# A change to a kernel

A Trainium2 kernel in raw Bass. Each change is traced through the code before it is run; then its result is given, and at the end why.

## The inputs

From the reference program:

~~~python
kernel_name = 'mk_adj_ffn_d1_adj_r2_ae7d67'
~~~

The reference program's inputs, by name, type and shape:

~~~text
x: float32 [16, 512, 128]
adj: int32 [16, 512, 512]
L0_gnn_W_msg: float32 [128, 128]
L0_gnn_W_upd: float32 [128, 128]
L0_gnn_bias: float32 [128]
L0_ffn_Wr: float32 [128, 8]
L0_ffn_br: float32 [8]
L0_ffn_ln_g: float32 [8, 128]
L0_ffn_ln_b: float32 [8, 128]
L0_ffn_W1: float32 [8, 128, 512]
L0_ffn_b1: float32 [8, 512]
L0_ffn_W2: float32 [8, 512, 128]
L0_ffn_b2: float32 [8, 128]
~~~

## The kernel

This version passes the check below. Parts that the changes do not touch are left out, as marked.

~~~python
import concourse.bass as bass
from concourse import mybir
from contextlib import ExitStack
def graph_then_experts_kernel(nc, x, adj, W_msg, W_upd, bias, Wr, br, ln_g, ln_b, W1, b1, W2, b2, out):
    fp32, fp16, i32, u32 = mybir.dt.float32, mybir.dt.float16, mybir.dt.int32, mybir.dt.uint32
    ALU = mybir.AluOpType
    ACT = mybir.ActivationFunctionType
    AX = mybir.AxisListType.X
    P = 128
    B, N, D = x.shape
    E, _, HID = W1.shape
    K = 2
    T = N // P
    C = HID // P
    NODES = B * N
    H = B // 2
    Q = 2 * T
    ROWS = 512
    SUB = ROWS // P
    REGION = NODES + ROWS
    TILES = K * NODES // ROWS + E - 1
    SPARE = E * REGION
    RW = D + 1
    EARLY = 5
    NOWHERE = 1 << 20
    EPS = 1e-5
    WSCALE = 64.0
    FAR = 3e38
    rows = nc.dram_tensor("expert_rows", [SPARE + ROWS, RW], fp32, kind="Internal").ap()
    results = nc.dram_tensor("expert_results", [K * NODES, D], fp32, kind="Internal").ap()
    ctx = ExitStack()
    with ctx:
        def sb(name, shape, dt=fp32):
            return ctx.enter_context(nc.sbuf_tensor(name, shape, dt))
        def pb(name, shape, dt=fp32):
            return ctx.enter_context(nc.psum_tensor(name, shape, dt))
        def sem(name):
            return ctx.enter_context(nc.semaphore(name))
# ... lines 39 to 58 left out
        Wrl = sb("Wrl", [D, E], fp16)
        W1h = sb("W1h", [D, E * HID], fp16)
        W1l = sb("W1l", [D, E * HID], fp16)
        W2h = sb("W2h", [P, E * C * D], fp16)
        W2l = sb("W2l", [P, E * C * D], fp16)
        gb_rows = sb("gb_rows", [2 * E, D])
        b1_rows = sb("b1_rows", [E * C, P])
# ... lines 66 to 70 left out
        adj_int = [sb(f"adj_int{g}", [P, T, N], i32) for g in range(2)]
        adj16 = [[sb(f"adj16_{q}{g}", [P, T, N], fp16) for g in range(2)] for q in range(2)]
        xn = sb("xn", [P, Q, D])
        xnT = sb("xnT", [D, 2 * N])
# ... lines 75 to 124 left out
        past = sb("past", [1, TILES, E])
        moved = sb("moved", [1, TILES, E])
        t_expert = sb("t_expert", [1, TILES])
        t_row = sb("t_row", [1, TILES])
        tile_expert = sb("tile_expert", [1, TILES], i32)
        tile_row = sb("tile_row", [1, TILES], i32)
        before = sb("before", [1, H, E])
        own = sb("own", [1, EARLY, E])
        limit = sb("limit", [1, EARLY])
        short = sb("short", [1, EARLY, H - 1, E])
        own_short = sb("own_short", [1, EARLY, H - 1, E])
        more = sb("more", [1, EARLY, H - 1])
        needed = sb("needed", [1, 2, EARLY])
        pads_part = sb("pads_part", [1, EARLY])
        needed_pads = sb("needed_pads", [1, EARLY], i32)
        needed_rows = sb("needed_rows", [1, 2, EARLY], i32)
        W1_raw = [adj_int[i][:, :, :].bitcast(fp32) for i in range(2)]
        W2_raw = [adj16[i // 2][i % 2][:, :, :].rearrange("p t n -> p (t n)").bitcast(fp32).rearrange("p (a d) -> p a d", d=D)
                  for i in range(4)]
        tin = [sb(f"tin{q}", [P, SUB, RW]) for q in range(2)]
        result_row = sb("result_row", [P, TILES, SUB], u32)
        tin16 = [tin[q][:, :, :].bitcast(fp16) for q in range(2)]
        tT = [sb(f"tT{q}", [D, 2, ROWS], fp16) for q in range(2)]
        gel = [adj_int[q][:, :, :].bitcast(fp32) for q in range(2)]
        gelh, gell = [adj16[q][0] for q in range(2)], [adj16[q][1] for q in range(2)]
        y = [sb(f"y{q}", [P, SUB, D]) for q in range(2)]
        send_to = [sb(f"send_to{q}", [P, SUB], u32) for q in range(2)]
        weight = sb("weight", [P, K, B * T])
        ex = sb("ex", [P, B * T])
        ex1 = sb("ex1", [P, B * T])
        yk = [[adj16[q][k][:, :, :].rearrange("p t n -> p (t n)").bitcast(fp32).rearrange("p (t d) -> p t d", t=Q)
               for k in range(K)] for q in range(2)]
        second = [gel[q][:, 0:2, :].rearrange("p a (t d) -> p (a t) d", t=T) for q in range(2)]
        total = [gel[q][:, 2:4, :].rearrange("p a (t d) -> p (a t) d", t=T) for q in range(2)]
        first = [xn, summed]
        bank = [pb(f"bank{i}", [P, 512]) for i in range(8)]
        ps_sum, ps_msg = bank[0:2], bank[2:4]
        ps_upd, ps_xnT, ps_rowT, ps_small = bank[4:8]
        ps_logit = ps_small[:, 0:Q * E]
        ps_rank = ps_small[:, Q * E:2 * Q * E]
        ps_placed = ps_small[:, 2 * Q * E:2 * Q * E + E]
        ps_deg = ps_small[:, 256:256 + Q]
        ps_gains, ps_hb = ps_upd[:, 0:64], ps_upd[:, 64:64 + E * C]
        ps_h = [bank[c][:, :] for c in range(C)]
        ps_tT = [bank[4 + q][:, :].bitcast(fp16) for q in range(2)]
        ps_y = bank[6:8]
        names = """x_in0 x_in1 adj_in0 adj_in1 msg_w_in const_in gains_in w1_in w2_in
            const_id0 const_id const_id16 wr_high wr_low bias_high bias_low const_tri0 const_tri const_pool const_dve
            bnA levelA gap_sqA dvarA sdA rsA shiftA xn xnT_ps xnT msg_ps upd_ps msg_high msg_low upd adj16
            sum_ps degm degr degw summed x2 bnB levelB gap_sqB dvarB sdB rsB half_out dvar2 sd2 rs2 rsBoth row32 row_high row_low
            rowT_ps rowT row_copied0 row_copied1 logit_ps lg0 lg lg2 member rank_ps pos picked dest free_row
            top1 hit1 key1 chosen1 onehot1 top2 hit2 key2 chosen2 onehot2 scattered0 scattered1
            gbT_ps gain offset b1T hb_ps h_bias w1h w1l w2h w2l
            cnt over ntile prod tile_end jump past texp t_expert moved t_row0 t_row1 table free_int own short own_short more needed needed_rows
            first_pads pads held
            tin0 tin1 tT_ps tT result_row h_ps gel gelh gell y_ps y sent0 sent1
            ex ex1 wt0 weight yk0 yk1 second first total stored0 stored1""".split()
        s = {n: sem(n) for n in names}
        const_loads = [(Wu_sb[:, :], W_upd),
                       (bias_row[:, :], bias.rearrange("(a n) -> a n", a=1)), (Wr_sb[:, :], Wr),
                       (br_all[:, :], br.rearrange("(a n) -> a n", a=1).broadcast_to([P, E]))]
        gain_loads = [(gb_rows[0:E, :], ln_g), (gb_rows[E:2 * E, :], ln_b),
                      (b1_rows[:, :], b1.rearrange("e (c p) -> (e c) p", p=P)),
                      (b2_all[:, :, :], b2.rearrange("(a e) d -> a e d", a=1).broadcast_to([P, E, D]))]
        block = ctx.enter_context(nc.Block())
        def pair_steps(eng, step):
            for n in range(4):
                step(n, n % 2)
            with eng.Fori(4, H - 1, 2) as n:
                step(n, 0)
                step(n + 1, 1)
            for n in (H, H + 1, H + 2):
                step(n, n % 2)
        def tile_steps(eng, step):
            for n in range(4):
                step(n, n % 2)
            with eng.Fori(4, TILES - 2, 2) as n:
                step(n, 0)
                step(n + 1, 1)
            for n in (TILES - 1, TILES, TILES + 1):
                step(n, n % 2)
        def sum_steps(eng, step):
            step(0, 0)
            step(1, 1)
            with eng.Fori(2, H - 1, 2) as p:
                step(p, 0)
                step(p + 1, 1)
        def has(n, lag, count=H):
            return not isinstance(n, int) or 0 <= n - lag < count
        def later(n, least):
            return not isinstance(n, int) or n >= least
        def loaded(eng, name, n, q, each=16):
            eng.wait_ge(s[f"{name}{q}"], each * (n // 2 + 1) if isinstance(n, int) else (n - q) * (each // 2) + each)
        def scattered(p, q):
            return 16 * K * Q * (p // 2) if isinstance(p, int) else (p - q - 1) * (8 * K * Q) + 8 * K * Q
        def at(n):
            return slice(n, n + 1) if isinstance(n, int) else bass.ds(n, 1)
        def pair_of(p):
            return slice(2 * p, 2 * p + 2) if isinstance(p, int) else bass.ds(2 * p, 2)
        def pair_x2(p, g=None):
            part = slice(0, Q) if g is None else slice(g * T, (g + 1) * T)
            return x2[:, at(p), part, :].rearrange("p o t d -> p (o t) d")
        def block_x2(p, t):
            return x2[:, at(p), t, :].rearrange("p o d -> p (o d)")
        def region_part(start):
            return rows[bass.ds(start, ROWS), :].rearrange("(p s) w -> p s w", p=P)
        def graph(tensor, b):
            return tensor[at(b)]
        @block.sync
        def _(sp):
            def load_x(n, q):
                sp.dma_start(x2[:, at(n), :, :].rearrange("p o t d -> p (o t) d"),
                             x[pair_of(n)].rearrange("g (t p) d -> p (g t) d", p=P)).then_inc(s[f"x_in{q}"], 16)
            load_x(0, 0)
            load_x(1, 1)
            def load_gains():
                for dst, src in gain_loads:
                    sp.dma_start(dst, src).then_inc(s["gains_in"], 16)
                sp.wait_ge(s["const_pool"], 1)
                sp.dma_start(region_part(SPARE), pad_rows[:, :, :]).then_inc(s["pads"], 16)
            def load_first_weights():
                sp.wait_ge(s["adj16"], B)
                for i in range(2):
                    sp.dma_start(W1_raw[i], W1.rearrange("e d h -> d e h")[:, 4 * i:4 * i + 4, :]).then_inc(s["w1_in"], 16)
            def load_second_weights():
                sp.wait_ge(s["sum_ps"], H)
                for i in range(4):
                    sp.dma_start(W2_raw[i], W2.rearrange("e (c h) d -> h (e c) d", h=P)[:, 2 * C * i:2 * C * (i + 1), :])\
                        .then_inc(s["w2_in"], 16)
            def step(n, q):
                if isinstance(n, int) and n == 3:
                    load_gains()
                if isinstance(n, int) and n == H:
                    load_first_weights()
                if isinstance(n, int) and n == H + 1:
                    load_second_weights()
                if has(n, 0):
                    if later(n, 2):
                        sp.wait_ge(s["dvarA"], n - 1)
                        load_x(n, q)
                    if not later(n, 1):
                        sp.wait_ge(s["const_in"], 16 * len(const_loads))
                    for g in range(2):
                        if later(n, 1):
                            sp.wait_ge(s["adj16"], 2 * n + g - 1)
                        sp.dma_start(adj_int[g][:, :, :], adj[at(2 * n + g)].rearrange("o (t p) n -> p (o t) n", p=P))\
                            .then_inc(s[f"adj_in{g}"], 16)
                if has(n, 3):
                    p, r = n - 3, 1 - q
                    made, through = 2 * p + 2, scattered(p, r)
                    sp.wait_ge(s["row_low"], made)
                    if later(p, 2):
                        sp.wait_ge(s[f"scattered{r}"], through)
                    for k in range(K):
                        sp.dma_start(row[r][:, k, :, 0:D], parts[:, :, :].bitcast(fp32)).then_inc(s[f"row_copied{r}"], 16)
            pair_steps(sp, step)
            sp.wait_ge(s["free_int"], 1)
            start = sp.value_load(free_int[0:1, 0:1], min_val=0, max_val=NODES)
            sp.dma_start(region_part(start), pad_rows[:, :, :]).then_inc(s["first_pads"], 16)
            sp.wait_ge(s["table"], 1)
            sp.wait_ge(s["needed_rows"], 1)
            def load_tile(t, q, counts=()):
                start = sp.value_load(tile_row[0:1, at(t)], min_val=0, max_val=SPARE)
                if counts:
                    sp.wait_ge(s["first_pads"], 16)
                for name, count in zip(("scattered0", "scattered1", "pads"), counts):
                    sp.wait_ge(s[name], count)
                if later(t, 2):
                    sp.wait_ge(s["tT_ps"], t - 1)
                    sp.wait_ge(s["result_row"], t - 1)
                sp.dma_start(tin[q][:, :, :], region_part(start)).then_inc(s[f"tin{q}"], 16)
            for t in range(EARLY):
                most = 16 * K * Q * (H // 2)
                counts = [sp.value_load(needed_rows[0:1, q, t:t + 1], min_val=16 * K * Q, max_val=most) for q in range(2)]
                counts.append(sp.value_load(needed_pads[0:1, t:t + 1], min_val=16, max_val=16 * E))
                load_tile(t, t % 2, counts)
            sp.wait_ge(s["pads"], 16 * E)
            for q in range(2):
                sp.wait_ge(s[f"scattered{q}"], most)
            load_tile(EARLY, EARLY % 2)
            with sp.Fori(EARLY + 1, TILES - 2, 2) as t:
                load_tile(t, 0)
                load_tile(t + 1, 1)
            load_tile(TILES - 1, 0)
            for q in range(2):
                sp.wait_ge(s[f"sent{q}"], 16 * SUB * ((TILES + 1 - q) // 2))
            by_pair = results.rearrange("(k h p t) d -> h k p t d", k=K, h=H, p=P)
            def load_results(p, q):
                if later(p, 2):
                    sp.wait_ge(s["first"], p - 1)
                    sp.wait_ge(s["second"], p - 1)
                for k in range(K):
                    sp.dma_start(yk[q][k], by_pair[at(p), k].rearrange("o p t d -> p (o t) d")).then_inc(s[f"yk{q}"], 16)
            sum_steps(sp, load_results)
        @block.gpsimd
        def _(pool):
            pool.memset(ident[:, :], 0.0).then_inc(s["const_id0"], 1)
            pool.wait_ge(s["const_id0"], 1)
            pool.affine_select(out=ident[:, :], in_=ident[:, :], compare_op=ALU.not_equal, fill=1.0,
                               base=0, pattern=[[-1, P]], channel_multiplier=1).then_inc(s["const_id"], 1)
            pool.wait_ge(s["const_id"], 1)
            pool.tensor_copy(ident16[:, :], ident[:, :]).then_inc(s["const_id16"], 1)
            pool.memset(earlier[:, :], 0.0).then_inc(s["const_tri0"], 1)
            pool.wait_ge(s["const_tri0"], 1)
            pool.affine_select(out=earlier[:, :], in_=earlier[:, :], compare_op=ALU.is_ge, fill=1.0,
                               base=0, pattern=[[-1, P]], channel_multiplier=1).then_inc(s["const_tri"], 1)
            pool.memset(ones16[:, :], 1.0)
            pool.memset(upto[:, :, :], 0.0).then_inc(s["const_tri0"], 1)
            pool.wait_ge(s["const_tri0"], 2)
            pool.affine_select(out=upto[:, :, :], in_=upto[:, :, :], compare_op=ALU.is_gt, fill=1.0,
                               base=0, pattern=[[-1, E], [1, E]], channel_multiplier=0)
            pool.iota(expert_no[:, :, :], pattern=[[0, Q], [1, E]], base=0, channel_multiplier=0,
                      allow_small_or_imprecise_dtypes=True)
            pool.iota(expert_no8[:, :, :], pattern=[[0, Q], [1, E]], base=E, channel_multiplier=0,
                      allow_small_or_imprecise_dtypes=True)
            pool.iota(result_rows[:, :, :, :], pattern=[[2 * N, H], [NODES, K], [1, Q]], base=0, channel_multiplier=Q)
            pool.iota(free_row[:, :], pattern=[[REGION, E]], base=0, channel_multiplier=0,
                      allow_small_or_imprecise_dtypes=True)
            pool.iota(steps32[:, :, :], pattern=[[0, E], [ROWS, NODES // ROWS]], base=0, channel_multiplier=0,
                      allow_small_or_imprecise_dtypes=True)
            for slot, tile, count in ((0, 0, 3), (3, 5, 2), (5, 3, 2), (7, 7, TILES - 7)):
                pool.iota(tile_no[:, slot:slot + count, :], pattern=[[1, count], [0, E]], base=tile, channel_multiplier=0,
                          allow_small_or_imprecise_dtypes=True)
            pool.memset(pad_rows[:, :, 0:D], 0.0)
            pool.memset(pad_rows[:, :, D:RW].bitcast(i32), NOWHERE)
            pool.memset(eps_col[:, :], EPS).then_inc(s["const_pool"], 1)
            def hold(before):
                if later(before, 1):
                    pool.wait_ge(s["held"], before)
                pool.tensor_tensor(held[:, :], ones16[:, 0:1], ones16[:, 0:1], ALU.mult).then_inc(s["held"], 1)
            def scatter(n, q):
                if not has(n, 3):
                    return
                p, q = n - 3, 1 - q
                pool.wait_ge(s["dest"], p + 1)
                loaded(pool, "row_copied", p, q, 16 * K)
                hold(p)
                for k in range(K):
                    for t in range(Q):
                        pool.indirect_dma_start(rows, bass.IndirectOffsetOnAxis(ap=dest[q][:, k, t:t + 1], axis=0),
                                                row[q][:, k, t, :], None).then_inc(s[f"scattered{q}"], 16)
            pair_steps(pool, scatter)
            def send(t, q):
                pool.wait_ge(s["y"], t + 1)
                hold(t + H)
                for u in range(SUB):
                    idx = send_to[q][:, u:u + 1]
                    pool.indirect_dma_start(results, bass.IndirectOffsetOnAxis(ap=idx, axis=0), y[q][:, u, :], None,
                                            bounds_check=K * NODES - 1, oob_is_err=False).then_inc(s[f"sent{q}"], 16)
            with pool.Fori(0, TILES - 2, 2) as t:
                send(t, 0)
                send(t + 1, 1)
            send(TILES - 1, 0)
        @block.tensor
        def _(pe):
# ... lines 380 to 393 left out
            def turn_nodes(p, g):
                pe.wait_ge(s["xn"], 2 * p + g + 1)
                if g or later(p, 1):
                    pe.wait_ge(s["xnT"], 2 * p + g)
                for t in range(T):
                    last = pe.transpose(ps_xnT[:, t * P:(t + 1) * P], xn[:, g * T + t, :], ident[:, :])
                last.then_inc(s["xnT_ps"], 1)
# ... lines 401 to 409 left out
            def messages(p, g):
                if isinstance(p, int) and p == 0 and g == 0:
                    for name, count in (("msg_w_in", 16), ("const_in", 16 * len(const_loads)), ("wr_low", 1), ("bias_low", 1)):
                        pe.wait_ge(s[name], count)
# ... lines 414 to 439 left out
            def neighbours(p, g, q):
                pe.wait_ge(s["msg_low"], 2 * p + g + 1)
                pe.wait_ge(s["adj16"], 2 * p + g + 1)
                if later(p, 1):
                    pe.wait_ge(s["summed"], p)
                for j in range(T):
                    to = ps_sum[g][:, j * D:(j + 1) * D]
                    for i in range(T):
                        pe.matmul(to, adj16[q][g][:, i, j * P:(j + 1) * P], msgh[q][:, g * T + i, :], start=(i == 0), stop=False)
                        pe.matmul(to, adj16[q][g][:, i, j * P:(j + 1) * P], msgl[q][:, g * T + i, :],
                                  start=False, stop=(i == T - 1))
            def degrees(p, q):
                for g in range(2):
                    for j in range(T):
                        for i in range(T):
                            last = pe.matmul(ps_deg[:, g * T + j:g * T + j + 1], adj16[q][g][:, i, j * P:(j + 1) * P],
                                             ones16[:, 0:1], start=(i == 0), stop=(i == T - 1))
                last.then_inc(s["sum_ps"], 1)
            def turn_gains():
                pe.wait_ge(s["gains_in"], 16 * len(gain_loads))
                pe.wait_ge(s["upd"], B)
                pe.transpose(ps_gains[:, 0:2 * E], gb_rows[:, :], ident[0:2 * E, 0:2 * E])
                pe.transpose(ps_gains[:, 2 * E:2 * E + E * C], b1_rows[:, :], ident[0:E * C, 0:E * C]).then_inc(s["gbT_ps"], 1)
            def offsets(first, count=2):
                if first == 0:
                    pe.wait_ge(s["b1T"], 1)
                    pe.wait_ge(s["w1_in"], 32)
                for e in range(first, first + count):
                    for c in range(C):
                        last = pe.matmul(ps_hb[:, e * C + c:e * C + c + 1], W1_raw[e // 4][:, e % 4, c * P:(c + 1) * P],
                                         offset[:, e:e + 1], start=True, stop=True)
                last.then_inc(s["hb_ps"], 1)
            def step(n, q):
                draining = isinstance(n, int) and n > H
                if has(n, 3):
                    turn_rows(n - 3, 0)
                if has(n, 1):
                    turn_nodes(n - 1, 0)
                if has(n, 3):
                    turn_rows(n - 3, 1)
                if has(n, 1):
                    messages(n - 1, 0)
                if has(n, 3):
                    if has(n, 2):
                        pe.wait_ge(s["degw"], n - 1)
                    logits(n - 3)
                    if draining:
                        offsets(4 * (n - H - 1))
                if has(n, 1):
                    turn_nodes(n - 1, 1)
                    updates(n - 1, 0)
                    messages(n - 1, 1)
                    updates(n - 1, 1)
                if has(n, 3):
                    rank(n - 3)
                if isinstance(n, int) and n == H:
                    turn_gains()
                if draining:
                    offsets(4 * (n - H - 1) + 2)
                if has(n, 1):
                    neighbours(n - 1, 0, 1 - q)
                    neighbours(n - 1, 1, 1 - q)
                    if has(n, 3):
                        pe.wait_ge(s["pos"], n - 2)
                        pe.wait_ge(s["free_row"], n - 2)
                    elif has(n, 2):
                        pe.wait_ge(s["degw"], n - 1)
                    degrees(n - 1, 1 - q)
# ... lines 508 to 513 left out
            def expert(t):
                return pe.value_load(tile_expert[0:1, at(t)], min_val=0, max_val=E - 1)
# ... lines 516 to 524 left out
            def hidden(t, q, e):
# ... lines 526 to 528 left out
                for c in range(C):
# ... lines 530 to 534 left out
                    pe.matmul(ps_h[c], W1h[:, w], low, start=False, stop=False)
                    pe.matmul(ps_h[c], W1l[:, w], high, start=False, stop=True).then_inc(s["h_ps"], 1)
            def output(t, q, e):
                if later(t, 2):
# ... lines 539 to 553 left out
            def tile_step(n, q):
                if has(n, -1, TILES):
                    turn(n + 1, 1 - q)
                if has(n, 0, TILES):
                    hidden(n, q, expert(n))
                if has(n, 1, TILES):
                    output(n - 1, 1 - q, expert(n - 1))
# ... lines 561 to 563 left out
        def _(act):
# ... lines 565 to 569 left out
            def nodes(p, g):
                act.wait_ge(s["shiftA"], p + 1)
                if later(p, 1):
                    act.wait_ge(s["xnT_ps"], 2 * p + g - 1)
                for t in range(g * T, (g + 1) * T):
                    last = act.activation(xn[:, t, :], block_x2(p, t), ACT.Identity, bias=shiftA[:, t:t + 1],
                                          scale=rs["A"][:, t:t + 1])
                last.then_inc(s["xn"], 1)
            def turned_rows(p, g):
                act.wait_ge(s["rowT_ps"], 2 * p + g + 1)
                if g == 0 and later(p, 1):
                    act.wait_ge(s["logit_ps"], p)
                act.activation(rowT[:, :, g * N:(g + 1) * N], ps_rowT[:, :].bitcast(fp16).rearrange("p (a n) -> p a n", a=2), ACT.Copy)\
                   .then_inc(s["rowT"], 1)
            def turned_nodes(p, g):
                act.wait_ge(s["xnT_ps"], 2 * p + g + 1)
                if g == 0 and later(p, 1):
                    act.wait_ge(s["upd_ps"], 2 * p)
                act.activation(xnT[:, g * N:(g + 1) * N], ps_xnT[:, :], ACT.Copy).then_inc(s["xnT"], 1)
            def convert(p, g, q):
                act.wait_ge(s[f"adj_in{g}"], 16 * (p + 1))
                if later(p, 2):
                    act.wait_ge(s["sum_ps"], p - 1)
                act.activation(adj16[q][g][:, :, :], adj_int[g][:, :, :], ACT.Copy).then_inc(s["adj16"], 1)
            def root(p, w):
                act.wait_ge(s[f"dvar{w}"], p + 1)
                if later(p, 1):
                    act.wait_ge(s[f"rs{w}"], p)
                act.activation(sd[w][:, :], dvar[w][:, :], ACT.Sqrt, scale=1.0 / D, bias=eps_col[:, :]).then_inc(s[f"sd{w}"], 1)
            def root2(p, q):
                act.wait_ge(s["dvar2"], p + 1)
                act.activation(sd2[q][:, :], dvar2[:, :], ACT.Sqrt, scale=1.0 / D, bias=eps_col[:, :]).then_inc(s["sd2"], 1)
            def high_messages(p, g, q):
                part = slice(g * T, (g + 1) * T)
                act.wait_ge(s["msg_ps"], 2 * p + g + 1)
                act.activation(msgh[q][:, part, :], ps_msg[g][:, :].rearrange("p (t d) -> p t d", t=T), ACT.Copy)\
                   .then_inc(s["msg_high"], 1)
            def updates(p, g, q):
                part = slice(g * T, (g + 1) * T)
                act.wait_ge(s["upd_ps"], 2 * p + g + 1)
                if g == 0 and later(p, 2):
                    act.wait_ge(s["summed"], p - 1)
                act.activation(upd[q][:, part, :], ps_upd[:, :].rearrange("p (t d) -> p t d", t=T), ACT.Copy).then_inc(s["upd"], 1)
            def high_rows(p, q):
                for g in range(2):
                    part = slice(g * T, (g + 1) * T)
                    act.wait_ge(s["row32"], 2 * p + g + 1)
                    if g == 0 and later(p, 1):
                        act.wait_ge(s["rowT_ps"], 2 * p)
                        loaded(act, "row_copied", p - 1, 1 - q, 16 * K)
                    act.activation(parts[:, part, 0:D], row32[:, part, :], ACT.Copy).then_inc(s["row_high"], 1)
            def gains():
                act.wait_ge(s["gbT_ps"], 1)
                act.mul(gain[:, :], ps_gains[:, 0:E], WSCALE).then_inc(s["gain"], 1)
                act.activation(offset[:, :], ps_gains[:, E:2 * E], ACT.Copy).then_inc(s["offset"], 1)
                act.activation(b1T[:, :], ps_gains[:, 2 * E:2 * E + E * C], ACT.Copy).then_inc(s["b1T"], 1)
            def first_weights(half):
                if half == 0:
                    act.wait_ge(s["gain"], 1)
                    act.wait_ge(s["w1_in"], 32)
                for e in range(4 * half, 4 * half + 4):
                    act.activation(W1h[:, e * HID:(e + 1) * HID], W1_raw[e // 4][:, e % 4, :], ACT.Copy, scale=gain[:, e:e + 1])\
                       .then_inc(s["w1h"], 1)
            def step(n, q):
                filling = isinstance(n, int) and n < 3
                if has(n, 1):
                    nodes(n - 1, 0)
                    if filling:
                        nodes(n - 1, 1)
                if has(n, 3):
                    turned_rows(n - 3, 0)
                if has(n, 1):
                    turned_nodes(n - 1, 0)
                if has(n, 3):
                    turned_rows(n - 3, 1)
                if isinstance(n, int) and n == H + 1:
                    first_weights(1)
                if has(n, 1):
                    if filling:
                        turned_nodes(n - 1, 1)
                        high_messages(n - 1, 0, 1 - q)
                        convert(n - 1, 0, 1 - q)
                    else:
                        nodes(n - 1, 1)
                        high_messages(n - 1, 0, 1 - q)
                        turned_nodes(n - 1, 1)
                if has(n, 0) and not filling:
                    convert(n, 0, q)
                if has(n, 1):
                    updates(n - 1, 0, 1 - q)
                if has(n, 2) and not filling:
                    root(n - 2, "B")
                if has(n, 1):
                    high_messages(n - 1, 1, 1 - q)
                    if filling:
                        convert(n - 1, 1, 1 - q)
                if has(n, 2):
                    if filling:
                        root(n - 2, "B")
                    root2(n - 2, q)
                if has(n, 1):
                    updates(n - 1, 1, 1 - q)
                if has(n, 0):
                    if filling and n == 2:
                        convert(n, 0, q)
                    if not filling or n == 2:
                        convert(n, 1, q)
                    root(n, "A")
                if has(n, 2):
                    high_rows(n - 2, q)
                if isinstance(n, int) and n == H:
                    gains()
                    first_weights(0)
            pair_steps(act, step)
            act.wait_ge(s["w2_in"], 64)
            for i in range(4):
                last = act.mul(W2h[:, i * 2 * HID:(i + 1) * 2 * HID], W2_raw[i][:, :, :].rearrange("p a d -> p (a d)"), WSCALE)
            last.then_inc(s["w2h"], 1)
            act.wait_ge(s["free_int"], 1)
# ... lines 689 to 691 left out
            act.wait_ge(s["member"], H)
            act.activation(ex[:, :], margin[:, :, :].rearrange("p b t -> p (b t)"), ACT.Exp).then_inc(s["ex"], 1)
            act.wait_ge(s["h_bias"], 1)
            act.wait_ge(s["table"], 1)
            def turned(t, q):
                act.wait_ge(s["tT_ps"], t + 1)
                if later(t, 2):
                    act.wait_ge(s["h_ps"], C * (t - 1))
                act.activation(tT[q][:, :, :].rearrange("p a r -> p (a r)"), ps_tT[q], ACT.Copy).then_inc(s["tT"], 1)
            def gelu(t, q):
                e = act.value_load(tile_expert[0:1, at(t)], min_val=0, max_val=E - 1)
                for c in range(C):
                    act.wait_ge(s["h_ps"], C * t + c + 1)
                    if c % 2 == 0 and later(t, 2):
                        act.wait_ge(s["gell"], 2 * (t - 2) + c // 2 + 1)
                    last = act.activation(gel[q][:, c, :], ps_h[c], ACT.Gelu, bias=h_bias[:, bass.ds(e * C + c, 1)],
                                          scale=1.0 / WSCALE)
                    if c % 2:
                        last.then_inc(s["gel"], 1)
            def tile_step(n, q):
                if has(n, -1, TILES):
                    turned(n + 1, 1 - q)
                if has(n, 0, TILES):
                    gelu(n, q)
            turned(0, 0)
            tile_steps(act, tile_step)
            act.wait_ge(s["weight"], 1)
            def store(p, q):
                act.wait_ge(s["total"], p + 1)
                act.dma_start(out[pair_of(p)].rearrange("g (t p) d -> p (g t) d", p=P), total[q]).then_inc(s[f"stored{q}"], 16)
            def weighted_second(p, q):
                if later(p, 2):
                    store(p - 2, q)
                loaded(act, "yk", p, q, 16 * K)
                for t in range(Q):
                    last = act.activation(second[q][:, t, :], yk[q][1][:, t, :], ACT.Copy, scale=weight[:, 1, at(p * Q + t)])
                last.then_inc(s["second"], 1)
            sum_steps(act, weighted_second)
            store(H - 2, 0)
            store(H - 1, 1)
            for q in range(2):
                act.wait_ge(s[f"stored{q}"], 16 * (H // 2))
        @block.vector
        def _(dve):
            def small_constants():
                dve.wait_ge(s["const_pool"], 1)
                dve.wait_ge(s["const_in"], 16 * len(const_loads))
                dve.tensor_copy(Wrh[:, :], Wr_sb[:, :]).then_inc(s["wr_high"], 1)
                dve.tensor_copy(bias_h[:, :], bias_row[:, :]).then_inc(s["bias_high"], 1)
                dve.wait_ge(s["wr_high"], 1)
                dve.tensor_tensor(Wrl[:, :], Wr_sb[:, :], Wrh[:, :], ALU.subtract).then_inc(s["wr_low"], 1)
                dve.wait_ge(s["bias_high"], 1)
                dve.tensor_tensor(bias_l[:, :], bias_row[:, :], bias_h[:, :], ALU.subtract).then_inc(s["bias_low"], 1)
            def wide(a, n=E):
                return a.unsqueeze(2).to_broadcast([P, Q, n])
            def block_stats(p, w, q, blocks):
                dve.wait_ge(s["const_id0"], 1)
                if w == "B":
                    dve.wait_ge(s["x2"], 2 * p + 2)
                else:
                    loaded(dve, "x_in", p, q)
                for t in blocks:
                    last = dve.bn_stats(stats[w][:, t, :], block_x2(p, t))
                last.then_inc(s[f"bn{w}"], 1)
            def both_halves(p, w, waits):
                dve.wait_ge(s[f"bn{w}"], waits)
                dve.tensor_tensor(gap[w][:, :], stats[w][:, :, 1], stats[w][:, :, 4], ALU.subtract)
                dve.tensor_tensor(spread[w][:, :], stats[w][:, :, 2], stats[w][:, :, 5], ALU.add)
                dve.tensor_tensor(mean2[w][:, :], stats[w][:, :, 1], stats[w][:, :, 4], ALU.add).then_inc(s[f"level{w}"], 1)
            def gap_square(p, w):
                dve.wait_ge(s[f"level{w}"], p + 1)
                dve.scalar_tensor_tensor(gap_sq[w][:, :], gap[w][:, :], D / 4.0, gap[w][:, :], ALU.mult, ALU.mult)\
                   .then_inc(s[f"gap_sq{w}"], 1)
            def variance(p, w):
                dve.wait_ge(s[f"gap_sq{w}"], p + 1)
                dve.tensor_tensor(dvar[w][:, :], gap_sq[w][:, :], spread[w][:, :], ALU.add).then_inc(s[f"dvar{w}"], 1)
            def inverse(p, w):
                dve.wait_ge(s[f"sd{w}"], p + 1)
                dve.reciprocal(rs[w][:, :], sd[w][:, :]).then_inc(s[f"rs{w}"], 1)
            def shift(p):
                dve.wait_ge(s["rsA"], p + 1)
                dve.scalar_tensor_tensor(shiftA[:, :], mean2["A"][:, :], -0.5, rs["A"][:, :], ALU.mult, ALU.mult)\
                   .then_inc(s["shiftA"], 1)
            def low_rows(p, g):
                part = slice(g * T, (g + 1) * T)
                dve.wait_ge(s["row_high"], 2 * p + g + 1)
                dve.tensor_tensor(parts[:, part, D:2 * D], row32[:, part, :], parts[:, part, 0:D], ALU.subtract)\
                   .then_inc(s["row_low"], 1)
            def result_places(p, q):
                if later(p, 2):
                    dve.wait_ge(s[f"scattered{q}"], scattered(p, q))
                dve.tensor_copy(row[q][:, :, :, D:RW].bitcast(i32).rearrange("p k t a -> p k (t a)"),
                                result_rows[:, at(p), :, :].rearrange("p o k t -> p (o k) t"))
            def degree_floor(p):
                dve.wait_ge(s["sum_ps"], p + 1)
                dve.tensor_scalar(degm[:, :], ps_deg[:, :], 1.0, None, ALU.max).then_inc(s["degm"], 1)
            def degree_inverse(p):
                dve.wait_ge(s["degm"], p + 1)
                dve.reciprocal(degr[:, :], degm[:, :]).then_inc(s["degr"], 1)
            def degree_weight(p):
                dve.wait_ge(s["degr"], p + 1)
                dve.scalar_tensor_tensor(degw[:, :], ps_deg[:, :], 0.0, degr[:, :], ALU.is_gt, ALU.mult).then_inc(s["degw"], 1)
# ... lines 794 to 800 left out
            def residual(p):
                dve.wait_ge(s["summed"], p + 1)
                for g in range(2):
                    dve.scalar_tensor_tensor(pair_x2(p, g), summed[:, g * T:(g + 1) * T, :], 0.0, pair_x2(p, g), ALU.max, ALU.add)\
                       .then_inc(s["x2"], 1)
            def biased_logits_a(p, q):
                dve.wait_ge(s["logit_ps"], p + 1)
                dve.tensor_tensor(lg0[:, :, :], ps_logit[:, :].rearrange("p (t e) -> p t e", t=Q), wide(sd2[q][:, :]), ALU.mult)\
                   .then_inc(s["lg0"], 1)
            def biased_logits_b(p):
                dve.wait_ge(s["lg0"], p + 1)
                dve.tensor_tensor(lg[:, :, :], lg0[:, :, :], br_all[:, :].unsqueeze(1).to_broadcast([P, Q, E]), ALU.add)\
                   .then_inc(s["lg"], 1)
            def largest(p, k):
                logits, ready = ((lg, "lg"), (lg2, "lg2"))[k]
                dve.wait_ge(s[ready], p + 1)
                dve.tensor_reduce(top[:, k, :], logits[:, :, :], AX, ALU.max).then_inc(s[f"top{k + 1}"], 1)
            def hits(p, k):
                dve.wait_ge(s[f"top{k + 1}"], p + 1)
                dve.tensor_tensor(hit[k][:, :, :], (lg, lg2)[k][:, :, :], wide(top[:, k, :]), ALU.is_equal).then_inc(s[f"hit{k + 1}"], 1)
            def keys(p, k):
                dve.wait_ge(s[f"hit{k + 1}"], p + 1)
                dve.scalar_tensor_tensor(key[k][:, :, :], hit[k][:, :, :], -float(E), expert_no8[:, :, :], ALU.mult, ALU.add)\
                   .then_inc(s[f"key{k + 1}"], 1)
            def choose(p, k):
                dve.wait_ge(s[f"key{k + 1}"], p + 1)
                dve.tensor_reduce(chosen[k][:, :], key[k][:, :, :], AX, ALU.min).then_inc(s[f"chosen{k + 1}"], 1)
            def mark(p, k):
                dve.wait_ge(s[f"chosen{k + 1}"], p + 1)
                dve.tensor_tensor(onehot[:, k, :, :], expert_no[:, :, :], wide(chosen[k][:, :]), ALU.is_equal)\
                   .then_inc(s[f"onehot{k + 1}"], 1)
            def without_first(p):
                dve.wait_ge(s["onehot1"], p + 1)
                dve.scalar_tensor_tensor(lg2[:, :, :], onehot[:, 0, :, :], -FAR, lg[:, :, :], ALU.mult, ALU.add)\
                   .then_inc(s["lg2"], 1)
            def members(p):
                dve.tensor_tensor(margin[:, at(p), :].rearrange("p o t -> p (o t)"), top[:, 1, :], top[:, 0, :], ALU.subtract)
                dve.wait_ge(s["onehot2"], p + 1)
                dve.tensor_tensor(member[:, :, :], onehot[:, 0, :, :], onehot[:, 1, :, :], ALU.add).then_inc(s["member"], 1)
            def low_messages(p, g, q):
                part = slice(g * T, (g + 1) * T)
                dve.wait_ge(s["msg_high"], 2 * p + g + 1)
                dve.tensor_tensor(msgl[q][:, part, :], ps_msg[g][:, :].rearrange("p (t d) -> p t d", t=T), msgh[q][:, part, :],
                                  ALU.subtract).then_inc(s["msg_low"], 1)
            def inner_a(p):
                dve.wait_ge(s["rsB"], p + 1)
                dve.tensor_tensor(half_out[:, :], dvar["B"][:, :], rs["B"][:, :], ALU.mult).then_inc(s["half_out"], 1)
            def inner_b(p):
                dve.wait_ge(s["half_out"], p + 1)
                dve.tensor_tensor(dvar2[:, :], half_out[:, :], rs["B"][:, :], ALU.mult).then_inc(s["dvar2"], 1)
            def places(p):
                dve.wait_ge(s["rank_ps"], p + 1)
                dve.tensor_copy(before[:, at(p), :].rearrange("a o e -> a (o e)"), free_row[0:1, :])
                dve.tensor_tensor(pos[:, :, :], ps_rank[:, :].rearrange("p (t e) -> p t e", t=Q),
                                  free_row[:, :].unsqueeze(1).to_broadcast([P, Q, E]), ALU.add).then_inc(s["pos"], 1)
            def pick(p):
                dve.wait_ge(s["pos"], p + 1)
                dve.tensor_tensor(free_row[:, :], free_row[:, :], ps_placed[:, :], ALU.add).then_inc(s["free_row"], 1)
                dve.tensor_tensor(picked[:, :, :, :], onehot[:, :, :, :],
                                  pos[:, :, :].unsqueeze(1).to_broadcast([P, K, Q, E]), ALU.mult).then_inc(s["picked"], 1)
            def destinations(p, q):
                dve.wait_ge(s["picked"], p + 1)
                with nc.allow_low_precision(reason="summed in float32: one whole number under 2 ** 24, and zeros"):
                    dve.tensor_reduce(dest[q][:, :, :], picked[:, :, :, :], AX, ALU.add).then_inc(s["dest"], 1)
            def rows_a(p, q):
                dve.wait_ge(s["sd2"], p + 1)
                dve.reciprocal(rs2[:, :], sd2[q][:, :]).then_inc(s["rs2"], 1)
                dve.tensor_scalar(meanB[:, :], mean2["B"][:, :], 0.5, None, ALU.mult)
            def rows_b(p):
                dve.wait_ge(s["rs2"], p + 1)
                dve.tensor_tensor(rsBoth[:, :], rs["B"][:, :], rs2[:, :], ALU.mult).then_inc(s["rsBoth"], 1)
            def rows_c(p):
                dve.wait_ge(s["rsBoth"], p + 1)
                for g in range(2):
                    for t in range(g * T, (g + 1) * T):
                        last = dve.tensor_scalar(row32[:, t, :], block_x2(p, t), meanB[:, t:t + 1], rsBoth[:, t:t + 1],
                                                 ALU.subtract, ALU.mult)
                    last.then_inc(s["row32"], 1)
            def first_weights(a, b):
                dve.wait_ge(s["w1h"], b)
                for e in range(a, b):
                    dve.scalar_tensor_tensor(W1l[:, e * HID:(e + 1) * HID], W1_raw[e // 4][:, e % 4, :], gain[:, e:e + 1],
                                             W1h[:, e * HID:(e + 1) * HID], ALU.mult, ALU.subtract).then_inc(s["w1l"], 1)
            def step(n, q):
                ahead, first, second, third = has(n, 0), has(n, 1), has(n, 2), has(n, 3)
                filling = isinstance(n, int) and n < 3
                if first:
                    inverse(n - 1, "A")
                if first:
                    shift(n - 1)
                if third:
# ... lines 892 to 926 left out
                if third:
                    hits(n - 3, 0)
                if second:
                    block_stats(n - 2, "B", q, (6, 7))
                if third:
                    keys(n - 3, 0)
                if second:
                    both_halves(n - 2, "B", 4 * (n - 2) + 4)
                if third:
                    choose(n - 3, 0)
                if second:
                    gap_square(n - 2, "B")
                if third:
                    mark(n - 3, 0)
                if second:
                    variance(n - 2, "B")
                if third:
                    without_first(n - 3)
                if first:
                    low_messages(n - 1, 0, 1 - q)
                if third:
                    largest(n - 3, 1)
                if first and filling:
                    low_messages(n - 1, 1, 1 - q)
                if second:
                    inverse(n - 2, "B")
                if third:
                    hits(n - 3, 1)
                if second:
                    inner_a(n - 2)
                if third:
                    keys(n - 3, 1)
                if second:
                    inner_b(n - 2)
                if third:
                    choose(n - 3, 1)
                if first and not filling:
                    low_messages(n - 1, 1, 1 - q)
                if third:
# ... lines 966 to 968 left out
                if ahead:
                    block_stats(n, "A", q, (4, 5, 6, 7))
                if second:
                    rows_a(n - 2, q)
                if ahead:
                    both_halves(n, "A", 4 * n + 4)
                if second:
                    rows_b(n - 2)
                if ahead:
# ... lines 978 to 983 left out
                if third:
                    pick(n - 3)
                if second:
                    rows_c(n - 2)
                if third:
                    destinations(n - 3, 1 - q)
            pair_steps(dve, step)
            dve.wait_ge(s["free_row"], H)
            dve.tensor_copy(free_int[:, :], free_row[0:1, :]).then_inc(s["free_int"], 1)
# ... lines 993 to 1044 left out
            for i in range(4):
                part = slice(i * 2 * HID, (i + 1) * 2 * HID)
                last = dve.scalar_tensor_tensor(W2l[:, part], W2_raw[i][:, :, :].rearrange("p a d -> p (a d)"), WSCALE, W2h[:, part],
                                                ALU.mult, ALU.subtract)
            last.then_inc(s["w2l"], 1)
            dve.wait_ge(s["ex"], 1)
            dve.tensor_scalar(ex1[:, :], ex[:, :], 1.0, None, ALU.add).then_inc(s["ex1"], 1)
            dve.wait_ge(s["ex1"], 1)
            dve.reciprocal(weight[:, 0, :], ex1[:, :]).then_inc(s["wt0"], 1)
            dve.wait_ge(s["wt0"], 1)
            dve.tensor_tensor(weight[:, 1, :], weight[:, 0, :], ex[:, :], ALU.mult).then_inc(s["weight"], 1)
            def note(t, q):
                loaded(dve, "tin", t, q)
                dve.tensor_copy(result_row[:, at(t), :].rearrange("p o u -> p (o u)"),
                                tin[q][:, :, D:RW].bitcast(u32).rearrange("p u a -> p (u a)")).then_inc(s["result_row"], 1)
            def split(t, q):
                for half in range(2):
                    part = slice(half * (C // 2), (half + 1) * (C // 2))
                    dve.wait_ge(s["gel"], 2 * t + half + 1)
                    dve.tensor_copy(gelh[q][:, part, :], gel[q][:, part, :]).then_inc(s["gelh"], 1)
                    dve.wait_ge(s["gelh"], 2 * t + half + 1)
                    dve.tensor_tensor(gell[q][:, part, :], gel[q][:, part, :], gelh[q][:, part, :], ALU.subtract)\
                       .then_inc(s["gell"], 1)
            def finish(t, q):
                e = dve.value_load(tile_expert[0:1, at(t)], min_val=0, max_val=E - 1)
                dve.wait_ge(s["y_ps"], t + 1)
                if later(t, 2):
                    dve.wait_ge(s[f"sent{q}"], 16 * SUB * (t // 2) if isinstance(t, int) else 8 * SUB * (t - q))
                dve.tensor_copy(send_to[q][:, :], result_row[:, at(t), :].rearrange("p o u -> p (o u)"))
                dve.scalar_tensor_tensor(y[q][:, :, :], ps_y[q][:, 0:SUB * D].rearrange("p (u d) -> p u d", u=SUB), 1.0 / WSCALE,
                                         b2_all[:, bass.ds(e, 1), :].to_broadcast([P, SUB, D]), ALU.mult, ALU.add)\
                   .then_inc(s["y"], 1)
            def tile_step(n, q):
                if has(n, 2, TILES):
                    finish(n - 2, q)
                if has(n, -1, TILES):
                    note(n + 1, 1 - q)
                if has(n, 0, TILES):
                    split(n, q)
            dve.wait_ge(s["gains_in"], 16 * len(gain_loads))
            note(0, 0)
            tile_steps(dve, tile_step)
            def add(p, q):
                dve.wait_ge(s["first"], p + 1)
                dve.wait_ge(s["second"], p + 1)
                if later(p, 2):
                    dve.wait_ge(s[f"stored{q}"], 16 * (p // 2) if isinstance(p, int) else 8 * (p - q))
                dve.tensor_tensor(total[q], first[q][:, :, :], second[q], ALU.add).then_inc(s["total"], 1)
            def combine(p, q):
                loaded(dve, "yk", p, q, 16 * K)
                if later(p, 2):
                    dve.wait_ge(s["total"], p - 1)
                for t in range(Q):
                    last = dve.scalar_tensor_tensor(first[q][:, t, :], yk[q][0][:, t, :], weight[:, 0, at(p * Q + t)], block_x2(p, t),
                                                    ALU.mult, ALU.add)
                last.then_inc(s["first"], 1)
                if later(p, 1):
                    add(p - 1, 1 - q)
            dve.wait_ge(s["weight"], 1)
            sum_steps(dve, combine)
            add(H - 1, 1)
_INS = ["x", "adj", "L0_gnn_W_msg", "L0_gnn_W_upd", "L0_gnn_bias", "L0_ffn_Wr", "L0_ffn_br", "L0_ffn_ln_g", "L0_ffn_ln_b",
        "L0_ffn_W1", "L0_ffn_b1", "L0_ffn_W2", "L0_ffn_b2"]
def kernel(**inputs):
    import numpy as _np
    import concourse.bacc as _bacc
    from concourse import mybir as _mybir
    from concourse.bass_utils import run_bass_kernel_spmd as _run
    nc = _bacc.Bacc("TRN2", target_bir_lowering=False, num_devices=1)
    arrays, args = {}, []
    for name in _INS:
        a = _np.ascontiguousarray(inputs[name])
        arrays[f"in_{name}_dram"] = a
        args.append(nc.dram_tensor(f"in_{name}_dram", a.shape, _mybir.dt.from_np(a.dtype), kind="ExternalInput").ap())
    args.append(nc.dram_tensor("out_dram", (16, 512, 128), _mybir.dt.float32, kind="ExternalOutput").ap())
    graph_then_experts_kernel(nc, *args)
    r = _run(nc, [arrays], core_ids=[0])
    return r.results[0]["out_dram"]
~~~

## The check

Each version is built for the chip and then run in the instruction-level simulator with its race detector on. The run must end, and the outputs must be finite and agree with the reference within bounds. A version can fail by a data race, a semaphore race, a deadlock, NaN or inf, wrong values, a read of memory that it has not written, or a refusal by the build. The simulator fills memory that was never written with NaN and refuses most reads of bytes that still belong to an earlier tile. The race detector takes semaphore waits and drains, with what follows from them, as order. Queue order serves between TensorE's matmuls and transposes, except in the row-tile case below; on another engine it does not order a compute instruction's write after an earlier compute instruction's read, whatever the distance. It also counts as data races, when nothing orders them, two engines on one PSUM bank and 32-partition quadrant, reads included; two matmuls from different row tiles of one tiling mode into one bank and quadrant; and two Pool instructions in which different Q7 cores both read or both write the same 16 partitions, the cores being counted from each operand's start partition. A wait on an engine's compute instruction covers its earlier compute instructions. Most reads of SBUF or PSUM bytes last written under another tensor's name are refused, padding included.

## Change 1, to the kernel above

~~~diff
--- before.py
+++ after.py
@@ -152,8 +152,7 @@
         weight = sb("weight", [P, K, B * T])
         ex = sb("ex", [P, B * T])
         ex1 = sb("ex1", [P, B * T])
-        yk = [[adj16[q][k][:, :, :].rearrange("p t n -> p (t n)").bitcast(fp32).rearrange("p (t d) -> p t d", t=Q)
-               for k in range(K)] for q in range(2)]
+        yk = [w[:, :].bitcast(fp32).rearrange("p (k t d) -> p k t d", k=K, t=Q) for w in (W1h, W1l, W2h, W2l)]
         second = [gel[q][:, 0:2, :].rearrange("p a (t d) -> p (a t) d", t=T) for q in range(2)]
         total = [gel[q][:, 2:4, :].rearrange("p a (t d) -> p (a t) d", t=T) for q in range(2)]
         first = [xn, summed]
@@ -178,7 +177,7 @@
             cnt over ntile prod tile_end jump past texp t_expert moved t_row0 t_row1 table free_int own short own_short more needed needed_rows
             first_pads pads held
             tin0 tin1 tT_ps tT result_row h_ps gel gelh gell y_ps y sent0 sent1
-            ex ex1 wt0 weight yk0 yk1 second first total stored0 stored1""".split()
+            ex ex1 wt0 weight y0_in0 y0_in1 y0_in2 y0_in3 y1_in0 y1_in1 y1_in2 y1_in3 second first total stored0 stored1""".split()
         s = {n: sem(n) for n in names}
         const_loads = [(Wu_sb[:, :], W_upd),
                        (bias_row[:, :], bias.rearrange("(a n) -> a n", a=1)), (Wr_sb[:, :], Wr),
@@ -204,11 +203,13 @@
             for n in (TILES - 1, TILES, TILES + 1):
                 step(n, n % 2)
         def sum_steps(eng, step):
-            step(0, 0)
-            step(1, 1)
-            with eng.Fori(2, H - 1, 2) as p:
-                step(p, 0)
-                step(p + 1, 1)
+            for i in range(4):
+                step(i, i)
+            with eng.Fori(4, H - 3, 4) as p:
+                for i in range(4):
+                    step(p + i, i)
+        def results_loaded(eng, k, p, i):
+            eng.wait_ge(s[f"y{k}_in{i}"], 16 if isinstance(p, int) else (p - i) * 4 + 16)
         def has(n, lag, count=H):
             return not isinstance(n, int) or 0 <= n - lag < count
         def later(n, least):
@@ -309,12 +310,12 @@
             for q in range(2):
                 sp.wait_ge(s[f"sent{q}"], 16 * SUB * ((TILES + 1 - q) // 2))
             by_pair = results.rearrange("(k h p t) d -> h k p t d", k=K, h=H, p=P)
-            def load_results(p, q):
-                if later(p, 2):
-                    sp.wait_ge(s["first"], p - 1)
-                    sp.wait_ge(s["second"], p - 1)
+            def load_results(p, i):
+                if later(p, 4):
+                    sp.wait_ge(s["first"], p - 3)
+                    sp.wait_ge(s["second"], p - 3)
                 for k in range(K):
-                    sp.dma_start(yk[q][k], by_pair[at(p), k].rearrange("o p t d -> p (o t) d")).then_inc(s[f"yk{q}"], 16)
+                    sp.dma_start(yk[i][:, k], by_pair[at(p), k].rearrange("o p t d -> p (o t) d")).then_inc(s[f"y{k}_in{i}"], 16)
             sum_steps(sp, load_results)
         @block.gpsimd
         def _(pool):
@@ -719,12 +720,13 @@
             def store(p, q):
                 act.wait_ge(s["total"], p + 1)
                 act.dma_start(out[pair_of(p)].rearrange("g (t p) d -> p (g t) d", p=P), total[q]).then_inc(s[f"stored{q}"], 16)
-            def weighted_second(p, q):
+            def weighted_second(p, i):
+                q = i % 2
                 if later(p, 2):
                     store(p - 2, q)
-                loaded(act, "yk", p, q, 16 * K)
+                results_loaded(act, 1, p, i)
                 for t in range(Q):
-                    last = act.activation(second[q][:, t, :], yk[q][1][:, t, :], ACT.Copy, scale=weight[:, 1, at(p * Q + t)])
+                    last = act.activation(second[q][:, t, :], yk[i][:, 1, t, :], ACT.Copy, scale=weight[:, 1, at(p * Q + t)])
                 last.then_inc(s["second"], 1)
             sum_steps(act, weighted_second)
             store(H - 2, 0)
@@ -1090,12 +1092,13 @@
                 if later(p, 2):
                     dve.wait_ge(s[f"stored{q}"], 16 * (p // 2) if isinstance(p, int) else 8 * (p - q))
                 dve.tensor_tensor(total[q], first[q][:, :, :], second[q], ALU.add).then_inc(s["total"], 1)
-            def combine(p, q):
-                loaded(dve, "yk", p, q, 16 * K)
+            def combine(p, i):
+                q = i % 2
+                results_loaded(dve, 0, p, i)
                 if later(p, 2):
                     dve.wait_ge(s["total"], p - 1)
                 for t in range(Q):
-                    last = dve.scalar_tensor_tensor(first[q][:, t, :], yk[q][0][:, t, :], weight[:, 0, at(p * Q + t)], block_x2(p, t),
+                    last = dve.scalar_tensor_tensor(first[q][:, t, :], yk[i][:, 0, t, :], weight[:, 0, at(p * Q + t)], block_x2(p, t),
                                                     ALU.mult, ALU.add)
                 last.then_inc(s["first"], 1)
                 if later(p, 1):
~~~

### Trace

1. The hunks in order.
- `yk`: four slots, viewing W1h, W1l, W2h and W2l as float32, in place of two slots in `adj16`.
- Names: `yk0 yk1` leave; `y0_in0..3` and `y1_in0..3` arrive.
- `sum_steps`: four static steps, then a loop in steps of 4. `results_loaded` is new.
- `load_results`: slot i, free after four pairs, one semaphore per (k, i).
- `weighted_second` (ACT): q = i % 2, waits on y1, reads `yk[i][:, 1, t, :]`.
- `combine` (DVE): the same with y0 and `yk[i][:, 0, t, :]`.

2. Shapes. The output is (16, 512, 128), so B=16, N=512, D=128, T=4, H=8, Q=8. `W1_raw` holds four experts of HID columns in each `[P, T, N]` tensor, giving E=8, HID=512, C=4. W1h and W1l are [128, 4096] fp16, and W2h and W2l are [128, 8·4·128 = 4096] fp16: 8192 bytes per partition each. As float32 that is 2048 elements, and K·Q·D = 2·8·128 = 2048, so the rearrange is exact. `yk[i][:, k]` is [128, 8, 128], matching the DMA source `p (o t) d`. Each operand slice is [128, 128], contiguous, in SBUF, starting at partition 0. No new allocation occurs, so space does not grow.

3. Semaphores. The lists hold 9, 11, 16, 20, 14, 12, 10, 20, 3, 13 and now 17 names: 145 where there were 139. The Trainium skill gives 256 per NeuronCore, of which some are reserved; 145 is below that.

4. Loop coverage. Static steps run p=0..3 with i=0..3. `Fori(4, H - 3, 4)` is Fori(4, 5, 4): one trip, value 4, with steps 4..7. All eight pairs are visited once, on SP, ACT and DVE alike. The loop value is a runtime value by the file's own use of `isinstance(n, int)` in every helper, so the dynamic branches are taken.

5. Load waits. For p=0..3 the wait is 16. For p=4+i it is (p − i)·4 + 16 = 4·4 + 16 = 32. Semaphore `y0_in0` receives pair 0's 16 and pair 4's 16, one DMA each. So pair 7 waits for 32 on `y0_in3` and `y1_in3`. Exact throughout.

6. Can pair 4's increments meet the wait for pair 0? Its DMA is issued after `first` ≥ 1 and `second` ≥ 1 (p − 3 = 1). `first` = 1 follows `combine(0)`, which waited for y0_in0 ≥ 16; `second` = 1 follows ACT's wait for y1_in0 ≥ 16. Thus each semaphore's first DMA has fully landed and been awaited before its second is issued. The skill's DMA warning about two transfers in flight sharing one semaphore therefore does not apply.

7. Slot reuse. Pair 4 overwrites W1h, last read by `combine(0)` and `weighted_second(0)`; the same two waits cover both. Pair 7 waits for `first` ≥ 4 and `second` ≥ 4, which means pair 3 is done. Both k halves are guarded by both engines' counts.

8. Are the weights still in use when the first results land on them? This is the main question, since slots 0..3 are written with no wait of their own. SP first waits `16 * SUB * ((TILES + 1 - q) // 2)`: TILES = 32 + 7 = 39, so 20 tiles on sent0 and 19 on sent1, all 39. Each send follows `pool.wait_ge(s["y"], t + 1)`. `finish(38)` produces y=39 after waiting `y_ps` ≥ 39. The body of `output` is left out, but y_ps must announce the finished sums, and `tile_step` calls `hidden(38)` before `output(38)`. By the skill, matmuls complete in program order, and by the check a wait on an engine's compute instruction covers its earlier compute instructions. PE therefore has no weight read outstanding.

9. Other users of those bytes. DVE's W1l and W2l writes and its reads of W1h and W2h precede the tile loop on DVE, so the wait on y covers them. ACT's writes of W1h (`first_weights`) and W2h (`act.mul`) precede every gelu; `split(38)` waits `gel` ≥ 78 before `finish(38)`, so they too lie behind y=39. All old writers and readers are ordered before the first result DMA.

10. Names. Results are written through views of W1h..W2l and read through the same views. Is anything read under another name? No: the bytes belong to one tensor throughout. Each slot is filled completely (2 × 1024 floats) before its readers run, and the DRAM rows in `results` are ordered by the sent waits as before.

11. Removed waits. DVE formerly waited for both k halves, as did ACT; now each waits only for its own half and reads only that half. `second` and `total` alias `gel`, whose last users (split on DVE, gelu on ACT) lie behind the sent chain that any result load implies. `first` uses xn and summed, likewise old data by then.

12. The lag-two buffers. `weighted_second(2)` runs `store(0, 0)`, waiting total ≥ 1, before rewriting second[0]; at p=7 it runs store(5, 1), waiting total ≥ 6. `combine(p)` waits total ≥ p − 1 before rewriting first[q]. In the loop, `add(p - 1, 1 - q)` at p=4 is add(3, 1), waiting stored1 ≥ 8·(3 − 1) = 16, which is store(1). At p=5, add(4, 0) waits stored0 ≥ 32, stores 0 and 2. Statically, add(2, 0) waits 16. The final add(7, 1) waits 16·3 = 48, stores 1, 3 and 5. Stores 6 and 7 close at 64 on each semaphore.

13. Deadlock? Loads 0..3 need nothing from the sum phase. Load 4 needs first=1 and second=1, both available from load 0. ACT's step 2 needs total=1, made in DVE's combine(1) call of add(0), which needs second=1. Step 7 follows the same pattern, with loads running up to four pairs ahead. No cycle forms.

14. Weighing. The riskiest new access is the first result DMA into W1h while PE might still multiply by it; the full `sent0`/`sent1` waits, through y and y_ps, close it. The remaining doubt is the left-out body of `output` and the one-trip loop in the builder. No fault was found, so the forecast is that the version passes.

Verdict before the run: it passes the check (chance of passing: 90 in 100).

### Result

The version failed with a data race.

~~~text
RaceCondition: Single-core race (core 0)
READ(W1h) without proper synchronization with prior op WRITE(W1h) that updates y0_in0 to 32, but this READ only waited on y0_in0 >= 16. The prior op is SDMA packets on HWDGE queue of SP (qSPDynamicHW) engines 0,1,2,3,4,5,6,7,8,9,10,11,12,13,14,15 (#99 on engine 0).
Prior Instruction I-554 :  SP DMACopy wait:S[second]>=1 out=[dt.float32@W1h_set:[[2048, 128], [1, 1024]]] in=[dt.float32@expert_results_set+524288:[[1024, 128], [1, 1024]]] queue=qSPDynamicHW mode=Copy oob_is_err=True cce_op=AluOpType.bypass single_packet=False ant_dge_precooked=True  update:S[y0_in0]+=16
Current Instruction I-6110 : DVE TensorScalarPtr wait:S[total]>=3 out=[dt.float32@xn_set:[[1024, 128], [1, 128]]] in=[dt.float32@W1h_set:[[2048, 128], [1, 128]], dt.float32@weight_set+32:[[128, 128], [1, 1]], dt.float32@x2_set+4096:[[8192, 128], [1, 128]]] op0=AluOpType.mult reverse0=False op1=AluOpType.add reverse1=False apply_transpose=False is_tensor_scalar_addr=False is_scalar_tensor_tensor=True is_tensor_tensor_scan=False negate_second_output=False 
~~~

## Trying a fix

The message sets DVE's read of W1h, which waited for y0_in0 >= 16, against SP's load that lifts y0_in0 to 32. The read belongs to pair 4: its wait is total >= 3, or p - 1, and its weight offset is 32, or p * Q. Those offsets are fixed numbers, so `Fori(4, H - 3, 4)`, which has one trip at H = 8, evidently handed the steps a plain integer 4. The new line in `results_loaded` takes every `int` for a first load and returns 16; pairs 4 to 7 need 32. ACT calls the same helper for y1 and has the same slip. A repair must derive the count from the pair whatever its type. `(p - i) * 4 + 16` gives 16 for pairs 0 to 3 and 32 for pairs 4 to 7. Mending the helper covers both engines.

~~~diff
--- before.py
+++ after.py
@@ -210,5 +210,5 @@
                     step(p + i, i)
         def results_loaded(eng, k, p, i):
-            eng.wait_ge(s[f"y{k}_in{i}"], 16 if isinstance(p, int) else (p - i) * 4 + 16)
+            eng.wait_ge(s[f"y{k}_in{i}"], (p - i) * 4 + 16)
         def has(n, lag, count=H):
             return not isinstance(n, int) or 0 <= n - lag < count
~~~

All eight reads on DVE and ACT now wait for the load of their own pair, whether the index is an integer or a runtime value. The second increment on each semaphore follows the first wait through `first` or `second`, so 16 and 32 are both reachable and ordered. The integer branches of `at`, `later` and the `stored` waits also give the right values for pairs 4 to 7. The remaining risk is an older use of the weight bytes hidden by this race. Chance of passing: 93 in 100.

The patched version passed the check.

The run confirms the count for integer indices: with `(p - i) * 4 + 16` in place of the constant 16, no race is left in the check. At H = 8 every step of the summing loop gets an integer, so the run does not exercise a runtime index in this helper; its formula is unchanged. The patch cures the fault for y0 and, through the same helper, for y1, though no run tested the y1 waits alone; the patched version was not run on a chip. Each added wait is for data the step reads, so nothing of the change is given up. `loaded` and `scattered` already have general integer forms.

## Why change 1 failed

The rule is that a read must be ordered after the load whose data it uses; where its own wait on the semaphore of those loads gives that order, the wait must count every load of that half of the slot up to the one being read. The second load is issued after `first` and `second` reach 1, and neither a wait for the first load nor the wait on `total` implies that it has landed. Before the change, `loaded` had a general int form, `each * (n // 2 + 1)`, and the summing loop had three trips.

A chip would be exposed as well: the Trainium skill lets only the full increment prove that data landed, so stale or half-written results could be used (not run).

The trace in hindsight. Step 4 went wrong: "The loop value is a runtime value by the file's own use of `isinstance(n, int)` in every helper, so the dynamic branches are taken." That test shows only that both kinds occur, not which kind a one-trip loop yields. Step 5 then computed 32 from the dynamic branch and called the waits "Exact throughout". Step 10 was wrong as well in saying that each slot "is filled completely (2 × 1024 floats) before its readers run": each reader waits only for its own half, and for pairs 4 to 7 the wait for 16 did not cover even the new load of that half. For the same pairs step 11's "now each waits only for its own half" did not hold, since the wait covered only the load of the pair four earlier. Step 14 named the one-trip loop as a doubt but did not test the int branch.

The printed code offered a check: the int branch of `results_loaded` is the constant 16, correct only for p below 4. Putting p=4 through both branches gives 16 against 32. The kernel's earlier printed loops ran at least two trips: `Fori(4, H - 1, 2)` two, the old `Fori(2, H - 1, 2)` three. The change thus made the first one-trip loop among the printed ones. That the builder turns it into an int is shown by the message and by the patched version, which differs from the failing one only in what an int gets; the printed kernel does not show it.

To carry over. When a change shrinks a `Fori` to a single trip, evaluate each wait helper's int branch for that trip's values too: a branch hard-coded for the first pass must still give the right count there.
